# A change to a kernel

A Trainium2 kernel in raw Bass. Each change is traced through the code before it is run; then its result is given, and at the end why.

## The inputs

From the reference program:

~~~python
kernel_name = 'mk_macaron_d1_jaxref_r8_813a41'
~~~

The reference program's inputs, by name, type and shape:

~~~text
L0_attn_x: float32 [16, 512, 128]
L0_attn_Wq: float32 [128, 128]
L0_attn_bq: float32 [128]
L0_attn_Wk: float32 [128, 128]
L0_attn_bk: float32 [128]
L0_attn_Wv: float32 [128, 128]
L0_attn_bv: float32 [128]
L0_attn_Wo: float32 [128, 128]
L0_attn_bo: float32 [128]
L0_attn_head_mask: float32 [16]
L0_ffn_gate_w: float32 [8, 128]
L0_ffn_w_gate: float32 [8, 128, 176]
L0_ffn_w_up: float32 [8, 128, 176]
L0_ffn_w_down: float32 [8, 176, 128]
L0_ffn_sw_gate: float32 [128, 352]
L0_ffn_sw_up: float32 [128, 352]
L0_ffn_sw_down: float32 [352, 128]
~~~

## The kernel

This version passes the check below. Parts that the changes do not touch are left out, as marked.

~~~python
import concourse.bass as bass
from concourse import mybir
from contextlib import ExitStack
F32 = mybir.dt.float32
F32R = mybir.dt.float32r
BF16 = mybir.dt.bfloat16
ALU = mybir.AluOpType
ACT = mybir.ActivationFunctionType
AX = mybir.AxisListType
P = 128
D = 128
E, F, FS = 8, 176, 352
ROUTED, HID = E * F, E * F + FS
TILES = -(-HID // P)
RTILES = ROUTED // P
S = 512
NT = S // P
# ... lines 18 to 24 left out
PRODUCTS = ((0, 0), (0, 1), (1, 0))
# ... lines 26 to 30 left out
X_USES = ("m1", "o3", "norm", "out", "m2", "o0", "v", "x", "m3", "o1", "q", "k", "m0", "o2")
EPS = 1e-5
TOPK_EPS = 1e-20
SCALE = 2.5
# ... lines 35 to 45 left out
    def half(self, per, more=0):
        const = (self.k // 2) * per + more
        return const if isinstance(self.j, int) else self.j * per + const
    def step(self, n):
        return Turn(self.j, self.k + n)
    def of(self, dram):
        return dram[self.k] if isinstance(self.j, int) else dram[self.j * 2 + self.k]
def need(eng, sem, value):
    if isinstance(value, int) and value <= 0:
        return
    eng.wait_ge(sem, value)
# ... lines 57 to 67 left out
def setup(nc, dram, w, feed):
    with ExitStack() as ctx:
# ... lines 70 to 72 left out
        down = sb("down_full", [P, TILES, D])
        wq, wk = sb("wq_full", [P, D]), sb("wk_full", [P, D])
        wo, mask_rows = sb("wo_full", [P, D]), sb("mask_rows", [P, 1])
        selector = sb("selector_full", [PARTS * E, P])
# ... lines 77 to 82 left out
        bank = ctx.enter_context(nc.psum_tensor("p_setup", [P, S], F32))
        begin, second = Turn(0, 0), Turn(0, 1)
# ... lines 85 to 95 left out
        def _(sp):
            feed.load_in(sp, begin)
            feed.load_in(sp, second)
            sp.dma_start(w.gate_w[:], dram["gate_w_t"]).then_inc(gate_w_loaded, 16)
            sp.dma_start(w.rank[:], dram["rank"]).then_inc(rank_loaded, 16)
# ... lines 101 to 111 left out
            for dst, name in ((w.bv, "bv"), (w.bo, "bo")):
                sp.dma_start(dst[:], dram[name].rearrange("(a n) -> a n", a=1)
                             .to_broadcast([P, dram[name].shape[0]])).then_inc(attn_loaded, 16)
            sp.wait_ge(attn_loaded, 16 * 7)
        @block.tensor
        def _(pe):
            pe.wait_ge(ident_loaded, 16)
            feed.prep_transpose(pe, bank, begin)
            feed.prep_transpose(pe, bank, second)
            pe.wait_ge(gate_w_loaded, 16)
            feed.prep_logits(pe, bank, begin)
        @block.scalar
        def _(act):
# ... lines 125 to 135 left out
            feed.norm_apply(act, second)
            for n, (loaded, value, full, high, _) in enumerate(splits):
                act.wait_ge(loaded, value)
                nc.scalar.activation(high, full, ACT.Copy).then_inc(high_done, 1)
                if n == 0:
                    feed.xt_copy(act, bank, begin)
                    feed.xt_copy(act, bank, second)
# ... lines 143 to 157 left out
        def _(dve):
# ... lines 159 to 161 left out
            feed.norm_stats(dve, second)
            for part in range(3):
                feed.norm_var(dve, begin, part)
            for n, (_, _, full, high, low) in enumerate(splits):
                dve.wait_ge(high_done, n + 1)
                nc.vector.tensor_tensor(low, full, high.bitcast(F32), ALU.subtract).then_inc(low_done, 1)
                if n == 0:
# ... lines 169 to 172 left out
                    nc.vector.tensor_copy(w.selector[0:PARTS * E, :], selector[:])
                if n == 1:
                    dve.wait_ge(rank_loaded, 16)
                    for part in range(feed.EARLY_PARTS):
                        feed.route(dve, bank, begin, part)
            dve.wait_ge(attn_loaded, 16 * 7)
            nc.vector.tensor_scalar(w.wo[:], wo[:], mask_rows[:], None, ALU.mult)
            dve.wait_ge(low_done, len(splits))
class NormBuffers:
    def __init__(self, sb):
        self.stats = sb("stats", [P, NT, 6])
        self.mean_sum, self.mean_diff, self.m2 = sb("mean_sum", [P, NT]), sb("mean_diff", [P, NT]), sb("m2", [P, NT])
        self.mean, self.diff2, self.var_within = sb("mean", [P, NT]), sb("diff2", [P, NT]), sb("var_within", [P, NT])
        self.var_eps, self.rstd = sb("var_eps", [P, NT]), sb("rstd", [P, NT])
def normalisation(nc, dve, x_in, xn, n, x_in_loaded, stats_done, var_ready, rstd_ready, normed, xn_turned):
    V = nc.vector
    STEPS = 3
    def norm_stats(b):
# ... lines 191 to 193 left out
        last.then_inc(stats_done, 1)
    def norm_var(b):
        even_mean, even_m2, odd_mean, odd_m2 = (n.stats[:, :, i] for i in (1, 2, 4, 5))
        dve.wait_ge(stats_done, b.count(STEPS, 1))
        V.tensor_tensor(n.mean_sum[:], even_mean, odd_mean, ALU.add)
        V.tensor_tensor(n.mean_diff[:], even_mean, odd_mean, ALU.subtract)
        V.tensor_tensor(n.m2[:], even_m2, odd_m2, ALU.add).then_inc(stats_done, 1)
        dve.wait_ge(stats_done, b.count(STEPS, 2))
        V.tensor_scalar(n.mean[:], n.mean_sum[:], 0.5, None, ALU.mult)
        V.scalar_tensor_tensor(n.diff2[:], n.mean_diff[:], 0.25, n.mean_diff[:], ALU.mult, ALU.mult)
        V.tensor_scalar(n.var_within[:], n.m2[:], 1.0 / D, EPS, ALU.mult, ALU.add).then_inc(stats_done, 1)
        dve.wait_ge(stats_done, b.count(STEPS, 3))
        need(dve, rstd_ready, b.count(1))
        V.tensor_tensor(n.var_eps[:], n.diff2[:], n.var_within[:], ALU.add).then_inc(var_ready, 1)
    def norm_apply(b):
        dve.wait_ge(rstd_ready, b.count(1, 1))
        need(dve, xn_turned, b.count(1))
        for t in range(NT):
            last = V.tensor_scalar(xn[:, t, :], x_in[b.par][:, t, :], n.mean[:, t:t + 1],
                                   n.rstd[:, t:t + 1], ALU.subtract, ALU.mult)
        last.then_inc(normed, 1)
    return norm_stats, norm_var, norm_apply
def statistics(nc, dve, x_in, n, x_in_loaded, stats_done, var_ready, applied, steps_applied):
    V = nc.vector
    STEPS = 3
    def norm_stats(b):
# ... lines 220 to 222 left out
        last.then_inc(stats_done, 1)
    def norm_var(b):
        even_mean, even_m2, odd_mean, odd_m2 = (n.stats[:, :, i] for i in (1, 2, 4, 5))
        dve.wait_ge(stats_done, b.count(STEPS, 1))
        V.tensor_tensor(n.mean_sum[:], even_mean, odd_mean, ALU.add)
        V.tensor_tensor(n.mean_diff[:], even_mean, odd_mean, ALU.subtract)
        V.tensor_tensor(n.m2[:], even_m2, odd_m2, ALU.add).then_inc(stats_done, 1)
        dve.wait_ge(stats_done, b.count(STEPS, 2))
        need(dve, applied, b.count(steps_applied))
        V.tensor_scalar(n.mean[:], n.mean_sum[:], 0.5, None, ALU.mult)
        V.scalar_tensor_tensor(n.diff2[:], n.mean_diff[:], 0.25, n.mean_diff[:], ALU.mult, ALU.mult)
        V.tensor_scalar(n.var_within[:], n.m2[:], 1.0 / D, EPS, ALU.mult, ALU.add).then_inc(stats_done, 1)
        dve.wait_ge(stats_done, b.count(STEPS, 3))
        V.tensor_tensor(n.var_eps[:], n.diff2[:], n.var_within[:], ALU.add).then_inc(var_ready, 1)
    return norm_stats, norm_var
class AttentionFront:
    NORM_STEPS = 3
    PACK_DMA = (2 * len(PRODUCTS) + MAX_PARTS) * 16
    def __init__(self, nc, ctx, w, src):
# ... lines 242 to 245 left out
        self.x_in = pair(sb, "x_in", [P, NT, D])
        self.centred, self.xn = sb("centred", [P, NT, D]), sb("xn", [P, NT, D])
# ... lines 248 to 253 left out
        self.stats_done, self.var_ready, self.norm_step = sem("stats_done"), sem("var_ready"), sem("norm_step")
# ... lines 255 to 262 left out
    def pack_block(self, sp, b, o, c):
        part = PRODUCTS[c][o == "k"]
        sp.wait_ge((self.high_ready, self.low_ready)[part][o], b.count(1, 1))
        sp.dma_start(self.w.pack[o][b.par][c:P:STEP, :, :].bitcast(F32), (self.high, self.low)[part][o][:].bitcast(F32))\
            .then_inc(self.packed[b.par], 16)
    def clear_max_rows(self, sp, b):
        for m in range(MAX_PARTS):
            sp.dma_start(self.w.pack["q"][b.par][max_row(m):P:ROWS, :, :].bitcast(F32),
                         self.w.zero_rows[:].unsqueeze(1).to_broadcast([QUAD, NQ, S])).then_inc(self.packed[b.par], 16)
    def turn_x(self, pe, bank, b, n):
        need(pe, self.x_bank_drained, n)
        pe.wait_ge(self.norm_step, b.count(self.NORM_STEPS, self.NORM_STEPS))
        for t in range(NT):
            last = self.nc.tensor.transpose(bank[:, t * P:(t + 1) * P], self.xn[:, t, :], self.w.ident[:])
        last.then_inc(self.x_bank_filled, 1)
    def project_qk(self, pe, bank, b, weights, n):
# ... lines 279 to 281 left out
        matmul(bank[:], weights[0][:], self.xt_high[:], start=True, stop=False)
        matmul(bank[:], weights[1][:], self.xt_high[:], start=False, stop=False)
        matmul(bank[:], weights[0][:], self.xt_low[:], start=False, stop=True).then_inc(self.x_bank_filled, 1)
    def project_v(self, pe, bank, n):
        pe.wait_ge(self.x_bank_drained, n)
        for t in range(NT):
            last = self.nc.tensor.matmul(bank[:, t * P:(t + 1) * P], self.xt[:, t * P:(t + 1) * P], self.w.wv[:],
                                         start=True, stop=True)
        last.then_inc(self.x_bank_filled, 1)
    def x_copy(self, act, bank, b, n):
        act.wait_ge(self.x_bank_filled, n + 1)
        need(act, self.xt_low_ready, b.count(1))
        self.nc.scalar.activation(self.xt[:], bank[:], ACT.Copy).then_inc(self.x_bank_drained, 1)
# ... lines 295 to 297 left out
    def operand(self, act, bank, b, o, bias, n):
        act.wait_ge(self.x_bank_filled, n + 1)
        need(act, self.low_ready[o], b.count(1))
        self.nc.scalar.activation(self.full[o][:], bank[:], ACT.Identity, bias=bias[:])\
# ... lines 302 to 307 left out
    def centre(self, pool, b):
        per_row = self.norm.mean[:].unsqueeze(2).to_broadcast([P, NT, D])
        pool.wait_ge(self.var_ready, b.count(1, 1))
        self.nc.gpsimd.tensor_tensor(self.centred[:], self.x_in[b.par][:], per_row, ALU.subtract)\
            .then_inc(self.norm_step, 1)
    def root(self, pool, b):
        pool.wait_ge(self.var_ready, b.count(1, 1))
        self.nc.gpsimd.tensor_tensor(self.norm.rstd[:], self.norm.var_eps[:], self.w.minus_half[:, 0:NT], ALU.pow)\
            .then_inc(self.norm_step, 1)
    def scale(self, pool, b, turned):
        per_row = self.norm.rstd[:].unsqueeze(2).to_broadcast([P, NT, D])
        pool.wait_ge(self.norm_step, b.count(self.NORM_STEPS, 2))
        need(pool, self.x_bank_filled, turned)
        self.nc.gpsimd.tensor_tensor(self.xn[:], self.centred[:], per_row, ALU.mult).then_inc(self.norm_step, 1)
    def x_rest(self, pool, b):
        pool.wait_ge(self.xt_high_ready, b.count(1, 1))
        self.nc.gpsimd.tensor_tensor(self.xt_low[:], self.xt[:], self.xt_high[:].bitcast(F32),
                                     ALU.subtract).then_inc(self.xt_low_ready, 1)
    def operand_low(self, pool, b, o):
        pool.wait_ge(self.high_ready[o], b.count(1, 1))
        self.nc.gpsimd.tensor_tensor(self.low[o][:], self.full[o][:], self.high[o][:].bitcast(F32), ALU.subtract)\
            .then_inc(self.low_ready[o], 1)
    def values(self, dve, bank, b, n):
        w = self.w
        dve.wait_ge(self.x_bank_filled, n + 1)
        self.nc.vector.tensor_tensor(w.values[b.par][:, :, :, 0:HD],
                                     bank[:].rearrange("p (t h d) -> p t h d", t=NT, d=HD),
                                     w.bv[:].rearrange("p (h d) -> p h d", d=HD).unsqueeze(1)
                                     .to_broadcast([P, NT, HEADS, HD]), ALU.add).then_inc(self.x_bank_drained, 1)
class FeedBuffers:
    def __init__(self, nc, ctx):
# ... lines 339 to 341 left out
        self.x_in = pair(sb, "x_in", [P, NT, D])
        self.xn = pair(sb, "xn", [P, NT, D])
# ... lines 344 to 346 left out
        self.moment = {n: sb(n, [P, NT2]) for n in
                       ("mean_sum", "mean_diff", "m2", "mean", "diff2", "var_within", "var_eps", "rstd", "shift")}
        self.small = {n: sb(n, [P, NT2, E]) for n in
                      ("z", "tanh", "first_ranks", "first", "z2", "is_second", "second_ranks", "second",
                       "chosen", "denominator", "exps", "inverse", "scores", "picked", "combine", "rest")}
        self.one = {n: sb(n, [P, NT2]) for n in
                    ("top", "first_rank", "top2", "second_rank", "total", "total_inv", "sum2", "sum2_eps", "sum2_inv")}
        self.combine_parts = sb("combine_parts", [P, NT2, PARTS * E], BF16)
class Feed:
    ROUTE_PARTS = (2, 2, 2, 2, 3, 2, 2, 2, 2, 2, 2, 3)
    ROUTE_STEPS = sum(ROUTE_PARTS)
    EARLY_PARTS = 5
    STATS_STEPS = 4
    def __init__(self, nc, ctx, name, w, buffers, src):
        self.nc, self.w = nc, w
        sem = lambda n: ctx.enter_context(nc.semaphore(f"{name}_{n}"))
        pair = lambda make, n, *a: [make(f"{n}{i}", *a) for i in range(2)]
        self.x_in, self.xn, self.xt = buffers.x_in, buffers.xn, buffers.xt
        self.xt_high, self.xt_low, self.stats = buffers.xt_high, buffers.xt_low, buffers.stats
        self.moment, self.small, self.one = buffers.moment, buffers.small, buffers.one
        self.combine_parts = buffers.combine_parts
        self.x_in_loaded = pair(sem, "x_in_loaded")
        self.stats_done, self.var_ready, self.rstd_ready = sem("stats_done"), sem("var_ready"), sem("rstd_ready")
        self.shift_ready = sem("shift_ready")
        self.normed, self.xn_turned, self.xt_copied = sem("normed"), sem("xn_turned"), sem("xt_copied")
        self.xt_high_ready, self.xt_low_ready = sem("xt_high_ready"), sem("xt_low_ready")
        self.logits_ready, self.z_ready, self.tanh_ready = sem("logits_ready"), sem("z_ready"), sem("tanh_ready")
# ... lines 374 to 379 stand in the diff
    def prep_transpose(self, pe, bank, b):
        pe.wait_ge(self.normed, b.count(1, 1))
        if b.par == 0:
            need(pe, self.combine_copied, b.half(1))
        else:
            pe.wait_ge(self.xt_copied, b.count(1))
        for t in range(NT):
            last = self.nc.tensor.transpose(bank[:, t * P:(t + 1) * P], self.xn[b.par][:, t, :], self.w.ident[:])
        last.then_inc(self.xn_turned, 1)
    def prep_logits(self, pe, bank, b):
        pe.wait_ge(self.xt_copied, b.count(1, 2))
        for t in range(2 * NT):
            half, cols = t // NT, slice(t % NT * P, (t % NT + 1) * P)
            last = self.nc.tensor.matmul(bank[:, t * E:(t + 1) * E], self.xt[half][:, cols],
                                    self.w.gate_w[:], start=True, stop=True)
        last.then_inc(self.logits_ready, 1)
    def norm_apply(self, act, b):
        act.wait_ge(self.shift_ready, b.half(1, 1))
        need(act, self.xn_turned, b.count(1, -1))
        for t in range(NT):
            at = b.par * NT + t
            last = self.nc.scalar.activation(self.xn[b.par][:, t, :], self.x_in[b.par][:, t, :], ACT.Identity,
                                        bias=self.moment["shift"][:, at:at + 1], scale=self.moment["rstd"][:, at:at + 1])
        last.then_inc(self.normed, 1)
    def xt_copy(self, act, bank, b):
        act.wait_ge(self.xn_turned, b.count(1, 1))
        need(act, self.logits_ready, b.half(1))
        need(act, self.xt_low_ready, b.count(1, -1))
        self.nc.scalar.activation(self.xt[b.par][:], bank[:], ACT.Copy).then_inc(self.xt_copied, 1)
# ... lines 409 to 417 stand in the diff
        self.nc.gpsimd.tensor_tensor(self.moment["rstd"][:], self.moment["var_eps"][:], self.w.minus_half[:],
                                ALU.pow).then_inc(self.rstd_ready, 1)
    def xt_rest(self, pool, b):
        pool.wait_ge(self.xt_high_ready, b.count(1, 1))
        self.nc.gpsimd.tensor_tensor(self.xt_low[b.par][:], self.xt[b.par][:], self.xt_high[b.par][:].bitcast(F32),
                                ALU.subtract).then_inc(self.xt_low_ready, 1)
    def norm_stats(self, dve, b):
        V = self.nc.vector
        dve.wait_ge(self.x_in_loaded[b.par], b.half(16, 16))
# ... lines 427 to 514 stand in the diff
    PART_RING = 7
    NT2 = 2 * NT
    with ExitStack() as ctx:
        sb = lambda n, shape, dt=F32: ctx.enter_context(nc.sbuf_tensor(f"{name}_{n}", shape, dt))
        pb = lambda n, shape=(P, S): ctx.enter_context(nc.psum_tensor(f"{name}_{n}", list(shape), F32))
        sem = lambda n: ctx.enter_context(nc.semaphore(f"{name}_{n}"))
        pair = lambda make, n, *a: [make(f"{n}{i}", *a) for i in range(2)]
        x_res = pair(sb, "x_res", [P, NT, D])
        x_out = pair(sb, "x_out", [P, NT, D])
        combine_t = sb("combine_t", [P, 2, S], BF16)
        silu = pair(sb, "silu", [P, S])
        gated = pair(sb, "gated", [P, S])
        hidden = [sb(f"hidden{i}", [P, S]) for i in range(RING)]
        hid_high = [sb(f"hid_high{i}", [P, S], F32R) for i in range(PART_RING)]
        hid_low = [sb(f"hid_low{i}", [P, S], F32R) for i in range(PART_RING)]
        yt = sb("yt", [P, S])
        p_gate, p_up = pair(pb, "p_gate"), pair(pb, "p_up")
        p_spread = pb("p_spread")
        p_y = pair(pb, "p_y")
        p_prep = pb("p_prep")
        x_res_loaded, stored = pair(sem, "x_res_loaded"), pair(sem, "stored")
        zeroed = sem("zeroed")
        gate_ready, up_ready, spread_ready = sem("gate_ready"), sem("up_ready"), sem("spread_ready")
        silu_ready, gated_ready, weighted_ready = sem("silu_ready"), sem("gated_ready"), sem("weighted_ready")
        high_ready, low_ready, down_done = sem("high_ready"), sem("low_ready"), sem("down_done")
        y_copied, y_turned, out_ready = sem("y_copied"), sem("y_turned"), sem("out_ready")
        xt_high, xt_low = feed.xt_high, feed.xt_low
        xt_low_ready, combine_turned, combine_copied = feed.xt_low_ready, feed.combine_turned, feed.combine_copied
# ... lines 543 to 549 left out
        part = lambda turn, f: (turn.par * TILES + f) % PART_RING
# ... lines 551 to 553 left out
        def _(sp):
            def batch(b, first, last):
# ... lines 556 to 569 left out
                if not first:
# ... lines 571 to 579 left out
        def _(pe):
# ... lines 581 to 584 left out
            def prep_combine(b):
                pe.wait_ge(feed.route_step, b.half(feed.ROUTE_STEPS, feed.ROUTE_STEPS))
                out = p_prep[:].bitcast(BF16)
                for t in range(NT2):
                    last = nc.tensor.transpose(out[0:PARTS * E, t * P:(t + 1) * P],
# ... lines 590 to 599 left out
            def spread(b):
                need(pe, weighted_ready, b.count(RTILES))
                pe.wait_ge(combine_copied, b.half(1, 1))
                nc.tensor.matmul(p_spread[:], w.selector[:], combine_t[:, b.par, :],
                                 start=True, stop=True).then_inc(spread_ready, 1)
            def down(b, f):
                n, s = width(f), part(b, f)
# ... lines 607 to 616 left out
            def batch(b, first, last):
                pe.wait_ge(xt_low_ready, b.count(1, 1))
                for f in range(TILES):
# ... lines 620 to 622 left out
                    elif not first:
                        down(b.step(-1), TILES + f - LAG)
                    if f == (1 if first else 0):
                        if first:
                            prep_combine(b)
                        spread(b)
                    if f == 6 and not first:
                        final_transpose(b.step(-1))
                    if followed(b) and b.par == 0:
                        if f == 8:
                            feed.prep_transpose(pe, p_prep, b.step(2))
                        if f == 10:
                            feed.prep_transpose(pe, p_prep, b.step(3))
                        if f == 12:
                            feed.prep_logits(pe, p_prep, b.step(2))
# ... lines 638 to 641 left out
            def front_piece(at):
                c, d = following
                if at == 10:
                    pe.wait_ge(combine_copied, NB // 2)
                    front.turn_x(pe, p_prep, c, 0)
                if at == 15:
                    front.project_qk(pe, p_prep, c, w.wq, 1)
                if at == 17:
                    front.project_qk(pe, p_prep, c, w.wk, 2)
                if at == 18:
                    front.project_v(pe, p_prep, 3)
                if at == 20:
                    front.turn_x(pe, p_prep, d, 4)
                if at == 25:
                    front.project_qk(pe, p_prep, d, w.wq, 5)
                if at == 26:
                    front.project_qk(pe, p_prep, d, w.wk, 6)
# ... lines 659 to 665 left out
        def _(act):
            def combine_copy(b):
                act.wait_ge(combine_turned, b.half(1, 1))
                need(act, spread_ready, b.count(1))
                nc.scalar.activation(combine_t[0:PARTS * E, :, :].rearrange("p b s -> p (b s)"),
                                     p_prep[:].bitcast(BF16)[0:PARTS * E, :], ACT.Copy).then_inc(combine_copied, 1)
# ... lines 672 to 676 left out
            def high_tile(b, f):
# ... lines 678 to 682 left out
                need(act, down_done, b.count(TILES, f + 1 - PART_RING))
                nc.scalar.activation(hid_high[part(b, f)][0:n, :], hidden[s][0:n, :], ACT.Copy).then_inc(high_ready, 1)
            def y_copy(b):
                act.wait_ge(down_done, b.count(TILES, TILES))
                need(act, y_turned, b.count(1))
                nc.scalar.activation(yt[:], p_y[b.par][:], ACT.Copy).then_inc(y_copied, 1)
            def batch(b, first, last):
                for f in range(TILES):
                    silu_tile(b, f)
                    if first and f == 1:
                        combine_copy(b)
                    if f > 0:
                        high_tile(b, f - 1)
                    elif not first:
                        high_tile(b.step(-1), TILES - 1)
                    if f == 5 and not first:
                        y_copy(b.step(-1))
                    if f == 4 and not last:
                        need(act, up_ready, b.step(1).count(TILES, -TILES))
                        feed.xt_split(act, b.step(1))
                    if followed(b) and b.par == 0:
                        if f == 6:
                            feed.norm_apply(act, b.step(2))
                        if f == 7:
                            feed.norm_apply(act, b.step(3))
                        if f == 9:
                            feed.xt_copy(act, p_prep, b.step(2))
                        if f == 11:
# ... lines 711 to 717 stand in the diff
            def front_piece(at):
                c, d = following
                if at == 11:
                    front.x_copy(act, p_prep, c, 0)
                if at == 12:
                    front.x_split(act, 0)
                if at == 16:
                    front.operand(act, p_prep, c, "q", w.bq, 1)
                if at == 17:
                    front.operand_high(act, c, "q", 1)
                if at == 18:
                    front.operand(act, p_prep, c, "k", w.bk, 2)
                if at == 19:
                    front.operand_high(act, c, "k", 2)
                if at == 21:
                    front.x_copy(act, p_prep, d, 4)
                if at == 22:
                    front.x_split(act, 4)
                if at == 25:
                    front.operand(act, p_prep, d, "q", w.bq, 5)
                if at == 26:
                    front.operand_high(act, d, "q", 5)
                if at == 27:
                    front.operand(act, p_prep, d, "k", w.bk, 6)
            feed.tanh(act, Turn(0, 0))
            all_batches(act, batch)
            high_tile(Turn(0, NB - 1), TILES - 1)
            if front:
# ... lines 746 to 748 left out
        def _(pool):
            def low_tile(b, f):
                n, s, r = width(f), slot(b, f), part(b, f)
                pool.wait_ge(high_ready, b.count(TILES, f + 1))
                nc.gpsimd.tensor_tensor(hid_low[r][0:n, :], hidden[s][0:n, :],
                                        hid_high[r][0:n, :].bitcast(F32), ALU.subtract).then_inc(low_ready, 1)
            def batch(b, first, last):
                for f in range(TILES):
                    if f > 0:
                        low_tile(b, f - 1)
                    elif not first:
# ... lines 760 to 765 left out
            def front_piece(at):
# ... lines 767 to 771 left out
                if at == 8:
                    front.scale(pool, c, 0)
# ... lines 774 to 779 left out
                if at == 16:
                    front.scale(pool, d, 1)
# ... lines 782 to 795 left out
        def _(dve):
            V = nc.vector
            def gated_tile(b, f):
                n, s = width(f), slot(b, f)
                dve.wait_ge(silu_ready, b.count(TILES, f + 1))
                dve.wait_ge(up_ready, b.count(TILES, f + 1))
                if f < RTILES:
                    out = gated[f % 2]
                else:
                    need(dve, low_ready, b.count(TILES, f + 1 - RING))
                    out = hidden[s]
                V.tensor_tensor(out[0:n, :], silu[f % 2][0:n, :], p_up[f % 2][0:n, :], ALU.mult).then_inc(gated_ready, 1)
            def weighted_tile(b, f):
                dve.wait_ge(gated_ready, b.count(TILES, f + 1))
                dve.wait_ge(spread_ready, b.count(1, 1))
                need(dve, low_ready, b.count(TILES, f + 1 - RING))
                V.tensor_tensor(hidden[slot(b, f)][:], gated[f % 2][:], p_spread[:], ALU.mult).then_inc(weighted_ready, 1)
            def residual(b):
                dve.wait_ge(y_turned, b.count(1, 1))
                dve.wait_ge(x_res_loaded[b.par], b.half(16, 16))
                need(dve, stored[b.par], b.half(16))
                V.scalar_tensor_tensor(x_out[b.par][:], p_y[b.par][:].rearrange("p (t d) -> p t d", d=D), 0.5,
                                       x_res[b.par][:], ALU.mult, ALU.add).then_inc(out_ready, 1)
            def batch(b, first, last):
                for f in range(TILES):
                    if 0 < f <= RTILES:
                        weighted_tile(b, f - 1)
                    gated_tile(b, f)
                    if f == 7 and not first:
                        residual(b.step(-1))
                    if followed(b) and b.par == 0:
# ... lines 827 to 840 stand in the diff
                if at == 2:
                    front_stats(c)
                if at == 3:
                    front_var(c)
                if at == 11:
                    front_stats(d)
                if at == 13:
                    front_var(d)
                if at == 19:
                    front.values(dve, p_prep, c, 3)
            if front:
                front_stats, front_var = statistics(nc, dve, front.x_in, front.norm, front.x_in_loaded,
                                                    front.stats_done, front.var_ready, front.norm_step,
                                                    front.NORM_STEPS)
            for part in range(feed.EARLY_PARTS, len(feed.ROUTE_PARTS)):
                feed.route(dve, p_prep, Turn(0, 0), part)
            all_batches(dve, batch)
            residual(Turn(0, NB - 1))
def attention(nc, w, front, feed, src, dst):
    UNITS = NQ * NT
    AHEAD = 8
    PAIRS = 2 * UNITS
    RING = 4 * QUAD
    MAX_DMA = MAX_PARTS * 16
    MAX_SPLIT = MAX_PARTS
    inv_sqrt = 1.0 / HD ** 0.5
    with ExitStack() as ctx:
        sb = lambda n, shape, dt=F32: ctx.enter_context(nc.sbuf_tensor(f"attn_{n}", shape, dt))
        pb = lambda n, shape=(P, S): ctx.enter_context(nc.psum_tensor(f"attn_{n}", list(shape), F32))
        sem = lambda n: ctx.enter_context(nc.semaphore(f"attn_{n}"))
        pair = lambda make, n, *a: [make(f"{n}{i}", *a) for i in range(2)]
        x_res = pair(sb, "x_res", [P, NT, D])
        x_bias = sb("x_bias", [P, NT, D])
        x_out = pair(sb, "x_out", [P, NT, D])
# ... lines 875 to 878 left out
        exps = [sb(f"exps{i}", [P, 2, S]) for i in range(RING // 2)]
        o_raw = pair(sb, "o_raw", [P, S])
        sums_inv = sb("sums_inv", [P, NT, QUAD])
        o_norm = sb("o_norm", [P, NT, D])
# ... lines 883 to 951 left out
        def _(pe):
# ... lines 953 to 975 left out
            def times_values(b, u):
# ... lines 977 to 984 left out
                for h in range(QUAD):
                    last = nc.tensor.matmul(p_o[h * COLS:(h + 1) * COLS, :],
                                            values[b.par][:, t, g * QUAD + h, :],
                                            exps[(2 * u + h // 2) % len(exps)][:, h % 2, :], start=t == 0, stop=t == NT - 1,
# ... lines 989 to 1033 left out
            def pieces(b, u, is_first, is_last):
# ... lines 1035 to 1044 left out
                if u == 5:
                    turn_max(b, 2, uses(b, "m2"))
# ... lines 1047 to 1064 left out
                if u == 14:
                    if is_last:
                        pe.wait_ge(feed.z_ready, 1)
# ... lines 1068 to 1090 left out
        def _(act):
# ... lines 1092 to 1096 left out
            def exponential(b, n):
                act.wait_ge(exp_tile, b.count(PAIRS, n + 1))
                need(act, pv_done, b.count(UNITS, (n - len(exps)) // 2 + 1))
                nc.scalar.activation(exps[n % len(exps)][:], score_bank("exp", b, n)[:], ACT.Exp, scale=inv_sqrt)\
# ... lines 1101 to 1126 left out
            def pieces(b, u, half, is_first):
# ... lines 1128 to 1137 left out
                if now == (5, 1):
                    copy_max(b, 2, uses(b, "m2"))
# ... lines 1140 to 1165 left out
        def _(pool):
            G = nc.gpsimd
            def split_max(b, g, turned):
# ... lines 1169 to 1171 left out
                G.tensor_tensor(out[:, 0, :, :], neg_max[g % 2][:], w.zeros[:], ALU.add).then_inc(max_split, 1)
                pool.wait_ge(max_split, b.count(MAX_SPLIT * NQ, MAX_SPLIT * g + 1))
                G.tensor_tensor(out[:, 1, :, :], neg_max[g % 2][:], out[:, 0, :, :].bitcast(F32), ALU.subtract)\
# ... lines 1175 to 1181 left out
            def add_bias(b, drained):
                pool.wait_ge(x_res_loaded[b.par], b.half(16, 16))
                need(pool, x_bank_drained, drained)
                G.tensor_tensor(x_bias[:], x_res[b.par][:], w.bo[:].unsqueeze(1).to_broadcast([P, NT, D]),
                                ALU.add).then_inc(bias_ready, 1)
            def batch(b, is_first, is_last):
# ... lines 1188 to 1192 left out
                if there(e):
                    front.centre(pool, e)
                    front.root(pool, e)
                    front.scale(pool, e, 5 if is_first else uses(a, "x") + 1)
                split_max(b, 2, uses(a, "m0") + 1 if not is_first else FIRST_USES.index("m0") + 1)
                add_bias(b, 0 if is_first else uses(b, "out") + 1)
                pack_max(b, 2, uses(b, "m2") + 1)
# ... lines 1200 to 1205 left out
                if there(c):
                    split_max(c, 0, uses(b, "m2") + 1)
# ... lines 1208 to 1218 left out
        def _(dve):
            V = nc.vector
            norm_stats, norm_var = statistics(nc, dve, front.x_in, front.norm, front.x_in_loaded,
                                              front.stats_done, front.var_ready, front.norm_step,
                                              front.NORM_STEPS)
            def take_max(b, u, half):
# ... lines 1225 to 1230 left out
                V.tensor_reduce(neg_max[g % 2][:, j:j + 2, t], score_bank("max", b, n)[:], AX.X, ALU.max,
# ... lines 1232 to 1235 left out
            def normalise(b, g, n):
                quads = p_x[:].rearrange("p (t h c) -> p t h c", t=NT, c=COLS)
                dve.wait_ge(x_bank_filled, n + 1)
                V.reciprocal(sums_inv[:], quads[:, :, :, HD]).then_inc(sums_inverted, 1)
                dve.wait_ge(sums_inverted, b.count(NQ, g + 1))
                out = o_norm[:, :, g * QUAD * HD:(g + 1) * QUAD * HD].rearrange("p t (h d) -> p t h d", d=HD)
                V.tensor_tensor(out, quads[:, :, :, 0:HD], sums_inv[:].unsqueeze(3)
                                .to_broadcast([P, NT, QUAD, HD]), ALU.mult).then_inc(x_bank_drained, 1)
            def residual(b, n):
# ... lines 1245 to 1247 left out
                V.tensor_tensor(x_out[b.par][:], p_x[:].rearrange("p (t d) -> p t d", d=D), x_bias[:],
                                ALU.add).then_inc(x_bank_drained, 1)
# ... lines 1250 to 1259 left out
            def feed_pieces(now):
# ... lines 1261 to 1265 left out
                if now in steps:
                    feed.norm_var(dve, following[0], steps[now])
                part = 2 * (now[0] - 12) + now[1]
                if 0 <= part < feed.EARLY_PARTS:
                    feed.route(dve, p_x, following[0], part)
            def pieces(b, now, is_first):
                a, c, e = b.step(-1), b.step(1), b.step(2)
                if there(e):
                    if now == (2, 0):
                        norm_stats(e)
                    if now == (3, 0):
                        norm_var(e)
# ... lines 1278 to 1297 left out
class Weights:
    def __init__(self, nc, ctx):
        sb = lambda name, shape, dt=F32: ctx.enter_context(nc.sbuf_tensor(name, shape, dt))
        both = lambda name, shape: [sb(f"{name}_high", shape, F32R), sb(f"{name}_low", shape, F32R)]
        self.gate, self.up = both("gate", [P, HID]), both("up", [P, HID])
        self.down = both("down", [P, TILES, D])
        self.wq, self.wk = both("wq", [P, D]), both("wk", [P, D])
        self.wv, self.wo = sb("wv", [P, D]), sb("wo", [P, D])
        self.bq, self.bk, self.bv, self.bo = sb("bq", [P, 1]), sb("bk", [P, 1]), sb("bv", [P, D]), sb("bo", [P, D])
        self.gate_w = sb("gate_w", [P, E])
        self.rank = sb("rank", [P, NT, E])
# ... lines 1309 to 1315 left out
def program(nc, dram, out):
    after_ffn = nc.dram_tensor("after_ffn", [NB * S, D], F32, kind="Internal").ap()
    after_attn = nc.dram_tensor("after_attn", [NB * S, D], F32, kind="Internal").ap()
# ... lines 1319 to 1324 left out
        feed = Feed(nc, ctx, "ffn1", w, buffers, x)
# ... lines 1326 to 1330 left out
def kernel(**inputs):
# ... lines 1332 to 1343 left out
    arrays["rank"] = np.ascontiguousarray(np.broadcast_to(np.arange(E, 0, -1, dtype=np.float32), (P, NT, E)))
    tile_units = P // E
    units = lambda a: a.reshape(E, -1, RTILES, tile_units, a.shape[-1])
    by_tile = lambda a: units(a.transpose(0, 2, 1)[:, None]).transpose(4, 2, 0, 3, 1).reshape(D, ROUTED)
    arrays |= {"w_gate": by_tile(data["w_gate"]), "w_up": by_tile(data["w_up"]),
               "w_down": data["w_down"].reshape(E, RTILES, tile_units, D).transpose(0, 2, 1, 3).reshape(P, RTILES, D)}
    expert = np.arange(P) // tile_units
    arrays["selector"] = (np.arange(PARTS * E)[:, None] % E == expert[None, :]).astype(np.float32)
# ... lines 1352 to 1355 left out
    out = nc.dram_tensor("out", (NB, S, D), F32, kind="ExternalOutput").ap()
# ... lines 1357 to 1359 left out
~~~

## The check

Each version is built for the chip and then run in the instruction-level simulator with its race detector on. The run must end, and the outputs must be finite and agree with the reference within bounds. A version can fail by a data race, a semaphore race, a deadlock, NaN or inf, wrong values, a read of memory that it has not written, or a refusal by the build. The simulator fills memory that was never written with NaN and refuses most reads of bytes that still belong to an earlier tile.

## Change 1, to the kernel above

~~~diff
--- before.py
+++ after.py
@@ -374,6 +374,19 @@
         self.route_step = sem("route_step")
         self.combine_turned, self.combine_copied = sem("combine_turned"), sem("combine_copied")
         self.src_b = src.rearrange("(b p t) d -> b p t d", p=P, t=NT)
+    WIDE_IN_BANK = {"z": 1, "z2": 2, "is_second": 3, "second": 4, "chosen": 5, "tanh": 6, "combine": 2, "rest": 1}
+    NARROW_IN_BANK = {"first_rank": 0, "second_rank": 1, "total_inv": 2, "sum2": 3, "sum2_inv": 4,
+                      "mean_sum": 5, "m2": 6, "mean": 7, "var_within": 0}
+    def wide(self, name, bank):
+        if bank is None or name not in self.WIDE_IN_BANK:
+            return self.small[name][:]
+        at = self.WIDE_IN_BANK[name] * 2 * NT * E
+        return bank[:, at:at + 2 * NT * E].rearrange("p (t e) -> p t e", e=E)
+    def narrow(self, name, bank):
+        if bank is None or name not in self.NARROW_IN_BANK:
+            return (self.one[name] if name in self.one else self.moment[name])[:]
+        at = 7 * 2 * NT * E + self.NARROW_IN_BANK[name] * 2 * NT
+        return bank[:, at:at + 2 * NT]
     def load_in(self, sp, b):
         need(sp, self.normed, b.count(1, -1))
         sp.dma_start(self.x_in[b.par][:], b.of(self.src_b)).then_inc(self.x_in_loaded[b.par], 16)
@@ -409,9 +422,9 @@
     def xt_split(self, act, b):
         act.wait_ge(self.xt_copied, b.count(1, 1))
         self.nc.scalar.activation(self.xt_high[b.par][:], self.xt[b.par][:], ACT.Copy).then_inc(self.xt_high_ready, 1)
-    def tanh(self, act, b):
+    def tanh(self, act, b, kept=None):
         act.wait_ge(self.z_ready, b.half(1, 1))
-        self.nc.scalar.activation(self.small["tanh"][:], self.small["z"][:], ACT.Tanh, scale=0.5).then_inc(self.tanh_ready, 1)
+        self.nc.scalar.activation(self.wide("tanh", kept), self.wide("z", kept), ACT.Tanh, scale=0.5).then_inc(self.tanh_ready, 1)
     def rstd_duo(self, pool, b):
         pool.wait_ge(self.var_ready, b.half(1, 1))
         need(pool, self.normed, b.count(1))
@@ -427,88 +440,90 @@
         for t in range(NT):
             last = V.bn_stats(self.stats[:, b.par * NT + t, :], self.x_in[b.par][:, t, :])
         last.then_inc(self.stats_done, 1)
-    def norm_var(self, dve, b, part):
-        V, m = self.nc.vector, self.moment
+    def norm_var(self, dve, b, part, kept=None):
+        V, m = self.nc.vector, lambda name: self.narrow(name, kept)
         even_mean, even_m2, odd_mean, odd_m2 = (self.stats[:, :, i] for i in (1, 2, 4, 5))
         if part == 0:
             dve.wait_ge(self.stats_done, b.half(self.STATS_STEPS, 2))
-            V.tensor_tensor(m["mean_sum"][:], even_mean, odd_mean, ALU.add)
-            V.tensor_tensor(m["mean_diff"][:], even_mean, odd_mean, ALU.subtract)
-            V.tensor_tensor(m["m2"][:], even_m2, odd_m2, ALU.add).then_inc(self.stats_done, 1)
+            if kept is not None:
+                need(dve, self.combine_copied, b.half(1))
+            V.tensor_tensor(m("mean_sum"), even_mean, odd_mean, ALU.add)
+            V.tensor_tensor(m("mean_diff"), even_mean, odd_mean, ALU.subtract)
+            V.tensor_tensor(m("m2"), even_m2, odd_m2, ALU.add).then_inc(self.stats_done, 1)
         if part == 1:
             dve.wait_ge(self.stats_done, b.half(self.STATS_STEPS, 3))
             need(dve, self.shift_ready, b.half(1))
-            V.tensor_scalar(m["mean"][:], m["mean_sum"][:], 0.5, None, ALU.mult)
-            V.scalar_tensor_tensor(m["diff2"][:], m["mean_diff"][:], 0.25, m["mean_diff"][:], ALU.mult, ALU.mult)
-            V.tensor_scalar(m["var_within"][:], m["m2"][:], 1.0 / D, EPS, ALU.mult, ALU.add
+            V.tensor_scalar(m("mean"), m("mean_sum"), 0.5, None, ALU.mult)
+            V.scalar_tensor_tensor(m("diff2"), m("mean_diff"), 0.25, m("mean_diff"), ALU.mult, ALU.mult)
+            V.tensor_scalar(m("var_within"), m("m2"), 1.0 / D, EPS, ALU.mult, ALU.add
                             ).then_inc(self.stats_done, 1)
             dve.wait_ge(self.stats_done, b.half(self.STATS_STEPS, 4))
             need(dve, self.rstd_ready, b.half(1))
-            V.tensor_tensor(m["var_eps"][:], m["diff2"][:], m["var_within"][:], ALU.add).then_inc(self.var_ready, 1)
+            V.tensor_tensor(m("var_eps"), m("diff2"), m("var_within"), ALU.add).then_inc(self.var_ready, 1)
         if part == 2:
             dve.wait_ge(self.rstd_ready, b.half(1, 1))
             need(dve, self.normed, b.count(1))
-            V.scalar_tensor_tensor(m["shift"][:], m["mean"][:], -1.0, m["rstd"][:], ALU.mult, ALU.mult
+            V.scalar_tensor_tensor(m("shift"), m("mean"), -1.0, m("rstd"), ALU.mult, ALU.mult
                                    ).then_inc(self.shift_ready, 1)
-    def route(self, dve, bank, b, part):
-        V, one = self.nc.vector, self.one
-        per_token = lambda a: a[:].unsqueeze(2).to_broadcast([P, 2 * NT, E])
+    def route(self, dve, bank, b, part, kept=None):
+        V = self.nc.vector
+        wide, narrow = (lambda name: self.wide(name, kept)), (lambda name: self.narrow(name, kept))
+        per_token = lambda a: a.unsqueeze(2).to_broadcast([P, 2 * NT, E])
         logits = bank[:, 0:2 * NT * E].rearrange("p (t e) -> p t e", e=E)
-        z, rank = self.small["z"], self.w.rank[:, 0:1, :].to_broadcast([P, 2 * NT, E])
+        z, rank = wide("z"), self.w.rank[:, 0:1, :].to_broadcast([P, 2 * NT, E])
         done = [sum(self.ROUTE_PARTS[:part])]
         def step(instruction):
             instruction.then_inc(self.route_step, 1)
             done[0] += 1
             dve.wait_ge(self.route_step, b.half(self.ROUTE_STEPS, done[0]))
-        small = self.small
         parts = [self.combine_parts[:, :, i * E:(i + 1) * E] for i in range(PARTS)]
-        cw, rest = small["combine"], small["rest"]
+        cw, rest = wide("combine"), wide("rest")
         if part == 0:
             dve.wait_ge(self.logits_ready, b.half(1, 1))
             need(dve, self.tanh_ready, b.half(1))
-            step(V.tensor_reduce(one["top"][:], logits, AX.X, ALU.max))
-            V.tensor_tensor(z[:], logits, per_token(one["top"]), ALU.subtract).then_inc(self.z_ready, 1)
+            step(V.tensor_reduce(narrow("top"), logits, AX.X, ALU.max))
+            V.tensor_tensor(z, logits, per_token(narrow("top")), ALU.subtract).then_inc(self.z_ready, 1)
             dve.wait_ge(self.z_ready, b.half(1, 1))
-            step(V.scalar_tensor_tensor(small["first_ranks"][:], z[:], 0.0, rank, ALU.is_equal, ALU.mult))
+            step(V.scalar_tensor_tensor(wide("first_ranks"), z, 0.0, rank, ALU.is_equal, ALU.mult))
         if part == 1:
-            step(V.tensor_reduce(one["first_rank"][:], small["first_ranks"][:], AX.X, ALU.max))
-            step(V.tensor_tensor(small["first"][:], rank, per_token(one["first_rank"]), ALU.is_equal))
+            step(V.tensor_reduce(narrow("first_rank"), wide("first_ranks"), AX.X, ALU.max))
+            step(V.tensor_tensor(wide("first"), rank, per_token(narrow("first_rank")), ALU.is_equal))
         if part == 2:
-            step(V.scalar_tensor_tensor(small["z2"][:], small["first"][:], -3e38, z[:], ALU.mult, ALU.add))
-            step(V.tensor_reduce(one["top2"][:], small["z2"][:], AX.X, ALU.max))
+            step(V.scalar_tensor_tensor(wide("z2"), wide("first"), -3e38, z, ALU.mult, ALU.add))
+            step(V.tensor_reduce(narrow("top2"), wide("z2"), AX.X, ALU.max))
         if part == 3:
-            step(V.tensor_tensor(small["is_second"][:], small["z2"][:], per_token(one["top2"]), ALU.is_equal))
-            step(V.tensor_tensor(small["second_ranks"][:], small["is_second"][:], rank, ALU.mult))
+            step(V.tensor_tensor(wide("is_second"), wide("z2"), per_token(narrow("top2")), ALU.is_equal))
+            step(V.tensor_tensor(wide("second_ranks"), wide("is_second"), rank, ALU.mult))
         if part == 4:
-            step(V.tensor_reduce(one["second_rank"][:], small["second_ranks"][:], AX.X, ALU.max))
-            step(V.tensor_tensor(small["second"][:], rank, per_token(one["second_rank"]), ALU.is_equal))
-            step(V.tensor_tensor(small["chosen"][:], small["first"][:], small["second"][:], ALU.add))
+            step(V.tensor_reduce(narrow("second_rank"), wide("second_ranks"), AX.X, ALU.max))
+            step(V.tensor_tensor(wide("second"), rank, per_token(narrow("second_rank")), ALU.is_equal))
+            step(V.tensor_tensor(wide("chosen"), wide("first"), wide("second"), ALU.add))
         if part == 5:
             dve.wait_ge(self.tanh_ready, b.half(1, 1))
-            step(V.tensor_scalar(small["denominator"][:], small["tanh"][:], -1.0, 1.0, ALU.mult, ALU.add))
-            step(V.reciprocal(small["inverse"][:], small["denominator"][:]))
+            step(V.tensor_scalar(wide("denominator"), wide("tanh"), -1.0, 1.0, ALU.mult, ALU.add))
+            step(V.reciprocal(wide("inverse"), wide("denominator")))
         if part == 6:
-            step(V.scalar_tensor_tensor(small["exps"][:], small["tanh"][:], 1.0, small["inverse"][:],
+            step(V.scalar_tensor_tensor(wide("exps"), wide("tanh"), 1.0, wide("inverse"),
                                         ALU.add, ALU.mult))
-            step(V.tensor_reduce(one["total"][:], small["exps"][:], AX.X, ALU.add))
+            step(V.tensor_reduce(narrow("total"), wide("exps"), AX.X, ALU.add))
         if part == 7:
-            step(V.reciprocal(one["total_inv"][:], one["total"][:]))
-            step(V.tensor_tensor(small["scores"][:], small["exps"][:], per_token(one["total_inv"]), ALU.mult))
+            step(V.reciprocal(narrow("total_inv"), narrow("total")))
+            step(V.tensor_tensor(wide("scores"), wide("exps"), per_token(narrow("total_inv")), ALU.mult))
         if part == 8:
-            step(V.tensor_tensor(small["picked"][:], small["scores"][:], small["chosen"][:], ALU.mult))
-            step(V.tensor_reduce(one["sum2"][:], small["picked"][:], AX.X, ALU.add))
+            step(V.tensor_tensor(wide("picked"), wide("scores"), wide("chosen"), ALU.mult))
+            step(V.tensor_reduce(narrow("sum2"), wide("picked"), AX.X, ALU.add))
         if part == 9:
-            step(V.tensor_scalar(one["sum2_eps"][:], one["sum2"][:], TOPK_EPS, None, ALU.add))
-            step(V.reciprocal(one["sum2_inv"][:], one["sum2_eps"][:]))
+            step(V.tensor_scalar(narrow("sum2_eps"), narrow("sum2"), TOPK_EPS, None, ALU.add))
+            step(V.reciprocal(narrow("sum2_inv"), narrow("sum2_eps")))
         if part == 10:
-            step(V.scalar_tensor_tensor(cw[:], small["picked"][:], SCALE, per_token(one["sum2_inv"]),
+            step(V.scalar_tensor_tensor(cw, wide("picked"), SCALE, per_token(narrow("sum2_inv")),
                                         ALU.mult, ALU.mult))
             need(dve, self.combine_turned, b.half(1))
-            step(V.tensor_copy(parts[0], cw[:]))
+            step(V.tensor_copy(parts[0], cw))
         if part == 11:
-            step(V.tensor_tensor(rest[:], cw[:], parts[0], ALU.subtract))
-            step(V.tensor_copy(parts[1], rest[:]))
-            step(V.tensor_tensor(parts[2], rest[:], parts[1], ALU.subtract))
+            step(V.tensor_tensor(rest, cw, parts[0], ALU.subtract))
+            step(V.tensor_copy(parts[1], rest))
+            step(V.tensor_tensor(parts[2], rest, parts[1], ALU.subtract))
 def ffn(nc, name, w, feed, src, dst, front=None):
     LAG = 4
     RING = 4
@@ -711,7 +726,7 @@
                             feed.xt_copy(act, p_prep, b.step(3))
                     if followed(b) and b.par == 1:
                         if f == 1:
-                            feed.tanh(act, b.step(1))
+                            feed.tanh(act, b.step(1), p_prep)
                         if f == 13:
                             combine_copy(b.step(1))
                     front_piece(front_slot(b, f))
@@ -827,14 +842,14 @@
                         if f < 2:
                             feed.norm_stats(dve, b.step(2 + f))
                         if f in (2, 3):
-                            feed.norm_var(dve, b.step(2), f - 2)
+                            feed.norm_var(dve, b.step(2), f - 2, p_prep)
                         if f == 5:
-                            feed.norm_var(dve, b.step(2), 2)
+                            feed.norm_var(dve, b.step(2), 2, p_prep)
                         if f == 13:
-                            feed.route(dve, p_prep, b.step(2), 0)
+                            feed.route(dve, p_prep, b.step(2), 0, p_prep)
                     if followed(b) and b.par == 1:
                         if f + 1 < len(feed.ROUTE_PARTS):
-                            feed.route(dve, p_prep, b.step(1), f + 1)
+                            feed.route(dve, p_prep, b.step(1), f + 1, p_prep)
                     front_piece(front_slot(b, f))
             def front_piece(at):
                 c, d = following
~~~

### Trace

1. The diff in order.
 - New tables and `wide` / `narrow`: name views of a bank. A wide view is 64 columns (2\*NT\*E = 2\*4\*8) at index\*64; a narrow view is 8 columns at 448 + index\*8.
 - `tanh` gets `kept`: input z and output tanh may lie in the bank; semaphores `z_ready`, `tanh_ready`.
 - `norm_var` gets `kept`: mean_sum, m2, mean and var_within may lie in the bank; one new wait on `combine_copied`.
 - `route` gets `kept`: z, z2, is_second, second, chosen, tanh, combine, rest and five narrow names may lie in the bank.
 - ffn ACT: `feed.tanh(act, b.step(1), p_prep)` at f == 1 of odd batches.
 - ffn DVE: `norm_var` at f = 2, 3, 5 and `route` part 0 at f = 13 of even batches, parts 1 to 11 at f = 0 to 10 of odd batches, all with `p_prep`.

2. Do the views fit and stay apart? Logits take 0 to 63. Wide indices 1 to 6 take 64 to 447: z 64-127, z2 128-191, is_second 192-255, second 256-319, chosen 320-383, tanh 384-447. Narrow indices 0 to 7 take 448 to 511. The total is 512 fp32, exactly one 2 KiB bank. The overlays are combine on z2, rest on z, and var_within on first_rank. z2 is last read in part 3, and combine is written in part 10. z is last read by part 2 and by tanh, which part 5 awaits, and rest is written in part 11. var_within is consumed in norm_var part 1, long before first_rank. The layout closes.

3. Does any VectorE instruction take two PSUM tensors? The Trainium skill (PSUM page) states that the second would read as zeros. The operands, one by one:
 - mean_sum -> mean, and m2 -> var_within: one PSUM input each.
 - diff2 + var_within: diff2 is SBUF. mean with rstd: rstd is SBUF.
 - logits - top: top is SBUF. z with rank: rank is SBUF.
 - rank == first_rank: one. first\*-3e38 + z: first is SBUF.
 - z2 == top2, is_second\*rank, rank == second_rank, first + second: one each.
 - tanh with inverse, exps\*total_inv, scores\*chosen, picked\*sum2_inv: one each.
 - cw - parts[0], rest - parts[1]: parts are SBUF.
 PSUM outputs are all fp32; the bf16 `parts` stay in SBUF. GpSimd's `rstd_duo` touches rstd, var_eps and minus_half, none in the tables, so it never touches PSUM. Operands are legal.

4. Do the moments collide with an earlier user of `p_prep`? At batch 0, f = 2, `norm_var` part 0 for step(2) has k = 2, so `need(dve, self.combine_copied, b.half(1))` waits for 1. The first `combine_copy` increments that after reading the bank, and it follows `prep_combine`. For later pairs the count is the pair's own previous copy. That closes the front edge.

5. Do the moments survive until used? The next writer is `prep_transpose` at PE f == 8. It waits `normed`, which `norm_apply` raises after `shift_ready`, which `norm_var` part 2 raises after reading mean. Every bank read by DVE is then finished. ACT's `norm_apply` reads shift and rstd from SBUF. Closed by that chain.

6. Is the bank free when part 0 writes z at f = 13? `prep_logits` waits `xt_copied` for both halves, so ACT's reads are over. DVE waits `logits_ready`, so PE's writes are over. From there until `prep_combine`, which waits on the full `route_step` count, PE's printed pieces leave the bank alone. Closed against PE.

7. Is ACT kept off the bank while DVE works in it? Previously tanh and z were SBUF. Now `self.nc.scalar.activation(self.wide("tanh", kept), self.wide("z", kept), ...)` reads columns 64-127 and writes 384-447 of `p_prep`. Its only wait is `act.wait_ge(self.z_ready, b.half(1, 1))`. The z increment occurs in part 0, followed at once by DVE reading z again for first_ranks. The wait alone orders tanh against none of parts 1 to 4.

8. Could other semaphores order them? Run batch 1.
 - DVE f = 0: `gated_tile(1,0)`, then part 1, whose steps wait for completion.
 - DVE f = 1: `weighted_tile(1,0)`, `gated_tile(1,1)`, then part 2, which reads z and writes z2 at 128-191, then reads z2 for top2.
 - ACT f = 1: `silu_tile(1,1)`, `high_tile(1,0)`, then tanh. Some of `high_tile`'s waits are left out; at most it must follow hidden tile 0, made by `weighted_tile(1,0)`. That would put part 1 ahead of tanh.
 - Part 2 comes after `weighted_tile(1,0)` on DVE, so tile 0 cannot order part 2 before tanh. `gated_tile(1,1)` awaits `silu_ready` for tile 1, raised by ACT before tanh, so it does not order tanh before part 2 either.
 - The next link back, `gated_tile(1,2)` on `silu_tile(1,2)`, comes after part 2. Part 2's own steps wait only `route_step`; this pair's `tanh_ready` count appears first in part 5.
 Thus tanh and part 2 are unordered.

9. Does disjointness of columns rescue it? The two share bytes only as reads of z; tanh writes 384-447, while part 2 writes 128-191. The Trainium skill's PSUM page says ScalarE and VectorE on one bank and quadrant at once raise a collision, disjoint columns and even two reads included, with wrong data for readers and dropped writes. All 128 partitions are used by both, so every quadrant overlaps. In time, both start shortly after `silu_tile(1,1)` and `weighted_tile(1,0)`, so they fall near each other. The suspicion stands.

10. Remaining places. The attention calls pass no `kept`, so `p_x` holds logits only and all else is SBUF. The first pair's `feed.tanh(act, Turn(0, 0))` and parts 5 to 11 also pass none, matching SBUF z. No added wait forms a cycle: `combine_copied` for the previous pair depends on nothing from the new pair. The conditions of `followed` and `front_slot` are left out; the printed `front.turn_x` does wait for `combine_copied` at NB // 2.

11. Layout, operand count and the overlays hold. The fault met first is the unordered access of ACT's tanh and DVE's route part 2 to the one bank `p_prep` in the first odd batch that is followed by another pair. The expected report is a race in the form of a PSUM bank conflict; wrong values or a hang have no separate cause here. The remaining doubt is whether the detector counts same-bank accesses to disjoint columns.

Verdict before the run: it fails with a data race (chance of passing: 9 in 100).

### Result

The version failed with a data race.

~~~text
PsumBankConflict: PSUM bank conflict (core 0): DVE READ(ffn1_p_prep) and the earlier Activation WRITE(ffn1_p_prep) both use PSUM bank 7, partitions 0-31, and nothing orders them: the earlier instruction is Activation instruction #67 and engine DVE is only synchronized with Activation instructions through #65.
Prior Instruction I-2108 : ACT Activation wait:S[ffn1_z_ready]>=2 out=[dt.float32@ffn1_p_prep_set+384:[[512, 128], [1, 64]]] in=[dt.float32@ffn1_p_prep_set+64:[[512, 128], [1, 64]], 0, 0.5, 0] func=ActivationFunctionType.Tanh  update:S[ffn1_tanh_ready]++1
Current Instruction I-3470 : DVE TensorScalarPtr out=[dt.float32@ffn1_p_prep_set+128:[[512, 128], [1, 64]]] in=[dt.float32@feed_first_set:[[64, 128], [1, 64]], -300000000000000000000000000000000000000, dt.float32@ffn1_p_prep_set+64:[[512, 128], [1, 64]]] op0=AluOpType.mult reverse0=False op1=AluOpType.add reverse1=False apply_transpose=False is_tensor_scalar_addr=False is_scalar_tensor_tensor=True is_tensor_tensor_scan=False negate_second_output=False  update:S[ffn1_route_step]++1
~~~

## Why change 1 failed

Another version passed the same check. Against the failing version:

~~~diff
--- before.py
+++ after.py
@@ -374,7 +374,8 @@
         self.route_step = sem("route_step")
         self.combine_turned, self.combine_copied = sem("combine_turned"), sem("combine_copied")
         self.src_b = src.rearrange("(b p t) d -> b p t d", p=P, t=NT)
-    WIDE_IN_BANK = {"z": 1, "z2": 2, "is_second": 3, "second": 4, "chosen": 5, "tanh": 6, "combine": 2, "rest": 1}
+    WIDE_IN_BANK = {"z": 1, "z2": 2, "is_second": 3, "second": 4, "chosen": 5, "denominator": 6, "inverse": 3,
+                    "combine": 2, "rest": 1}
     NARROW_IN_BANK = {"first_rank": 0, "second_rank": 1, "total_inv": 2, "sum2": 3, "sum2_inv": 4,
                       "mean_sum": 5, "m2": 6, "mean": 7, "var_within": 0}
     def wide(self, name, bank):
@@ -422,9 +423,9 @@
     def xt_split(self, act, b):
         act.wait_ge(self.xt_copied, b.count(1, 1))
         self.nc.scalar.activation(self.xt_high[b.par][:], self.xt[b.par][:], ACT.Copy).then_inc(self.xt_high_ready, 1)
-    def tanh(self, act, b, kept=None):
+    def tanh(self, act, b):
         act.wait_ge(self.z_ready, b.half(1, 1))
-        self.nc.scalar.activation(self.wide("tanh", kept), self.wide("z", kept), ACT.Tanh, scale=0.5).then_inc(self.tanh_ready, 1)
+        self.nc.scalar.activation(self.small["tanh"][:], self.small["z"][:], ACT.Tanh, scale=0.5).then_inc(self.tanh_ready, 1)
     def rstd_duo(self, pool, b):
         pool.wait_ge(self.var_ready, b.half(1, 1))
         need(pool, self.normed, b.count(1))
@@ -482,7 +483,9 @@
             dve.wait_ge(self.logits_ready, b.half(1, 1))
             need(dve, self.tanh_ready, b.half(1))
             step(V.tensor_reduce(narrow("top"), logits, AX.X, ALU.max))
-            V.tensor_tensor(z, logits, per_token(narrow("top")), ALU.subtract).then_inc(self.z_ready, 1)
+            if kept is not None:
+                V.tensor_tensor(z, logits, per_token(narrow("top")), ALU.subtract)
+            V.tensor_tensor(self.small["z"][:], logits, per_token(narrow("top")), ALU.subtract).then_inc(self.z_ready, 1)
             dve.wait_ge(self.z_ready, b.half(1, 1))
             step(V.scalar_tensor_tensor(wide("first_ranks"), z, 0.0, rank, ALU.is_equal, ALU.mult))
         if part == 1:
@@ -726,7 +729,7 @@
                             feed.xt_copy(act, p_prep, b.step(3))
                     if followed(b) and b.par == 1:
                         if f == 1:
-                            feed.tanh(act, b.step(1), p_prep)
+                            feed.tanh(act, b.step(1))
                         if f == 13:
                             combine_copy(b.step(1))
                     front_piece(front_slot(b, f))
~~~

The failing version makes ScalarE a user of the routing bank while DVE's route parts work in it. `self.nc.scalar.activation(self.wide("tanh", kept), self.wide("z", kept), ACT.Tanh, scale=0.5)`, called with `p_prep`, reads columns 64 to 127 and writes 384 to 447. Its only wait is `act.wait_ge(self.z_ready, b.half(1, 1))`, met back in part 0.

I-3470 is route part 2: it reads `z` at +64 and writes `z2` at +128. DVE reaches it knowing ACT through #65, while tanh is #67. This pair's `tanh_ready` count is first awaited in part 5; the `need` in part 0 asks only for the previous pair's. The columns ScalarE writes are untouched by part 2, so the conflict is one of bank and quadrant. The deciding rule, from the message and the Trainium skill's PSUM page, is that two engines on one bank and quadrant must be ordered, even at disjoint columns.

The repair drops `"tanh"` from the table, writes a second `z` to `self.small["z"]`, and returns tanh to SBUF operands called without `p_prep`. ScalarE then leaves the bank alone in this window, so the cause is cured. The original kernel was protected the same way: tanh and `z` were SBUF.

A chip could be harmed too: where the two overlap in time, the skill gives `PSUM_COLLISION`, wrong reads and dropped writes. Whether they overlap on a chip is not run.

The trace in hindsight. The forecast was right. Step 8 decided it by running batch 1 and finding tanh and part 2 unordered; the message names that very pair, with `ffn1_z_ready` at 2 and columns +64, +128 and +384 as steps 2 and 9 have them. Step 8's bound on part 1 leaned on left-out waits of `high_tile`, and step 9's closeness in time was an estimate with `silu_tile` unprinted; the message confirms the lack of order without either. The result settles step 11's doubt: disjoint columns of one bank do count. No second fault was named.

To carry over. When a change moves scratch tensors into a shared PSUM bank, list every engine that touches the bank and find what orders each pair of accesses by different engines to one bank and quadrant, since between two engines disjoint columns give no protection.
